# A change to a kernel

A Trainium2 kernel in Tile for eight cores. Each change is traced through the code before it is run; then its result is given, and at the end why.

## The inputs

From the reference program:

~~~python
kernel_name = 'mk_macaron_d1_jaxref_r4_64ac9c'
~~~

The reference program's inputs, by name, type and shape, before any split over the cores:

~~~text
L0_attn_x: bfloat16 [8, 512, 512]
L0_attn_Wq: bfloat16 [512, 512]
L0_attn_Wk: bfloat16 [512, 512]
L0_attn_Wv: bfloat16 [512, 512]
L0_attn_Wo: bfloat16 [512, 512]
L0_ffn_w_gate_up: bfloat16 [4096, 512]
L0_ffn_w_proj: bfloat16 [512, 2048]
~~~

## The kernel

This version passes the check below.

~~~python
from concourse import mybir
import concourse.bass as bass
from concourse.libnrt import PhysicalAddress, get_dma_mask_from_physical, logical_to_physical_core_id
AX = ("core_a", "core_b", "hbm")
GROUPS = [list(range(8))]
def input_shard_spec():
    return {
        "L0_attn_x": (AX, None, None),
        "L0_ffn_w_gate_up": (AX, None),
        "L0_ffn_w_proj": (None, AX),
    }
def kernel(tc, ins, outs):
    nc = tc.nc
    bf, f32, u16 = mybir.dt.bfloat16, mybir.dt.float32, mybir.dt.uint16
    A, AF, X = mybir.AluOpType, mybir.ActivationFunctionType, mybir.AxisListType.X
    out = outs[0]
    from contextlib import ExitStack
    with ExitStack() as st:
        cp = st.enter_context(tc.sbuf_pool(name="cp", bufs=1))
        wk = st.enter_context(tc.sbuf_pool(name="wk", bufs=2))
        zp = st.enter_context(tc.sbuf_pool(name="zp", bufs=8))
        pp_ = st.enter_context(tc.sbuf_pool(name="pp", bufs=4))
        hp_ = st.enter_context(tc.sbuf_pool(name="hp", bufs=3))
        mm = st.enter_context(tc.psum_pool(name="mm", bufs=3))
        at = st.enter_context(tc.psum_pool(name="at", bufs=2))
        tpp = st.enter_context(tc.psum_pool(name="tpp", bufs=1))
        sst = ExitStack()
        sp = sst.enter_context(tc.sbuf_pool(name="sp", bufs=1))
        wnp = sst.enter_context(tc.sbuf_pool(name="wnp", bufs=2))
        wgu = sp.tile([128, 4, 512], bf, name="wgu")
        gsrc = ins["L0_ffn_w_gate_up"].rearrange("(a p) d -> p a d", p=128)
        xt = cp.tile([128, 4, 512], bf, name="xt")
        xsrc = ins["L0_attn_x"][0].rearrange("(a p) d -> p a d", p=128)
        wpj = sp.tile([128, 4, 256], bf, name="wpj")
        nc.sync.dma_start(out=wgu[:, 0, :], in_=gsrc[:, 0, :])
        nc.scalar.dma_start(out=xt[:, 0:2, :], in_=xsrc[:, 0:2, :])
        nc.sync.dma_start(out=wgu[:, 1:4, :], in_=gsrc[:, 1:4, :])
        nc.scalar.dma_start(out=wpj[:], in_=ins["L0_ffn_w_proj"].rearrange("(a p) h -> p a h", p=128))
        nc.sync.dma_start(out=xt[:, 2:4, :], in_=xsrc[:, 2:4, :])
        ident = cp.tile([128, 128], bf, name="ident")
        nc.gpsimd.memset(ident[:], 1.0)
        nc.gpsimd.affine_select(out=ident[:], in_=ident[:], pattern=[[1, 128]], compare_op=A.is_equal, fill=0.0, base=0, channel_multiplier=-1)
        mhalf = cp.tile([128, 1], f32, name="mhalf")
        nc.gpsimd.memset(mhalf[:], -0.5)
        ones = cp.tile([128, 1], bf, name="ones")
        nc.gpsimd.memset(ones[:], 1.0)
        smask = cp.tile([128, 256], f32, name="smask")
        nc.gpsimd.memset(smask[:], 0.0)
        nc.gpsimd.affine_select(out=smask[:], in_=smask[:], pattern=[[1, 256]], compare_op=A.is_ge, fill=1e30, base=0, channel_multiplier=-1)
        nc.gpsimd.affine_select(out=smask[:], in_=smask[:], pattern=[[-1, 256]], compare_op=A.is_ge, fill=1e30, base=128, channel_multiplier=1)
        col = cp.tile([128, 2], f32, name="col")
        nc.gpsimd.memset(col[:], -0.25)
        for r in range(4):
            nc.gpsimd.memset(col[32 * r : 32 * r + 16, 1:2], 0.0)
        nc.gpsimd.tensor_scalar(col[:, 0:1], col[:, 1:2], -1.0, -0.25, A.mult, A.add)
        qsel = (col[:, 0:1], col[:, 1:2])
        guw = [cp.tile([128, 8, 4, 128], bf, name=f"guw{p}") for p in range(4)]
        wpw = [cp.tile([128, 8, 512], bf, name=f"wpw{p}") for p in range(2)]
        mine = [sp.tile([128, 512], bf, name=f"mine{p}") for p in range(6)]
        def quant(w4, wq):
            def v(x):
                return x.rearrange("p (a g) e -> p a g e", a=4)
            def bc(x):
                return x.rearrange("p (a g) -> p a g", a=4).unsqueeze(3).to_broadcast([128, 4, 2, 64])
            s = wnp.tile([128, 8], f32, name="q_s")
            nc.vector.tensor_reduce(s[:].rearrange("p (a g) -> p a g", a=4), w4, X, A.add, apply_absolute_value=True)
            ab = wnp.tile([128, 8, 64], bf, name="q_ab")
            nc.vector.tensor_scalar(v(ab[:].bitcast(u16)), w4.bitcast(u16), 0x7FFF, None, A.bitwise_and)
            sc = wnp.tile([128, 8], bf, name="q_sc")
            nc.vector.tensor_scalar(sc[:], s[:], 1.0 / 64, 1e-8, A.mult, A.max)
            th = wnp.tile([128, 8], bf, name="q_th")
            nc.vector.tensor_scalar(th[:], sc[:], 0.5, None, A.mult)
            yield
            sg = wnp.tile([128, 8, 64], bf, name="q_sg")
            nc.vector.scalar_tensor_tensor(v(sg[:].bitcast(u16)), w4.bitcast(u16), 0x8000, bc(sc[:].bitcast(u16)), A.bitwise_and, A.bitwise_or)
            yield
            nc.vector.tensor_tensor(v(ab[:]), v(ab[:]), bc(th[:]), A.is_gt)
            nc.vector.tensor_tensor(wq[:], ab[:], sg[:], A.mult)
            yield
        wT = {}
        wn = {}
        def wd(n, behind=True):
            wT[n] = cp.tile([128, 4, 512], bf, name="t" + n)
            wn[n] = wnp.tile([128, 4, 512], bf, name="n" + n, tag="wn")
            if behind:
                nc.gpsimd.memset(wn[n][:, 0, 0:1], 0.0)
            nc.sync.dma_start(out=wn[n][:], in_=ins["L0_attn_" + n].rearrange("(a p) d -> p a d", p=128))
        def wt(n, a):
            tp = at.tile([128, 4, 128], bf, name="tpw", tag="S")
            for k in range(4):
                nc.tensor.transpose(tp[:, k, :], wn[n][:, a, k * 128 : k * 128 + 128], ident[:])
            nc.scalar.copy(wT[n][:, :, a * 128 : a * 128 + 128], tp[:])
        cst = ExitStack()
        cc = cst.enter_context(tc.collective(replica_groups=GROUPS, shared_outs=[g[:] for g in guw] + [w[:] for w in wpw], sems=6))
        def ln_stats(src):
            stt = wk.tile([128, nc.vector.BN_STATS_DIM], f32, name="ln_s")
            nc.vector.bn_stats(stt[:], src)
            mv = wk.tile([128, 2], f32, name="ln_mv")
            nc.vector.bn_aggr(mv[:], stt[:])
            rs = wk.tile([128, 1], f32, name="ln_r")
            nc.gpsimd.tensor_scalar(rs[:], mv[:, 1:2], 1e-5, None, A.add)
            nc.gpsimd.tensor_tensor(rs[:], rs[:], mhalf[:], A.pow)
            return mv, rs
        def ln_norm(src, tag="ln_x", stats=None):
            mv, rs = stats or ln_stats(src)
            xn = wk.tile([128, 512], bf, name="ln_x", tag=tag)
            eng = nc.vector if stats else nc.gpsimd
            eng.tensor_scalar(xn[:], src, mv[:, 0:1], rs[:], A.subtract, A.mult)
            return xn
        def ln_T(xn, dst):
            tp = mm.tile([128, 4, 128], bf, name="tpl", tag="mm")
            for k in range(4):
                nc.tensor.transpose(tp[:, k, :], xn[:, k * 128 : k * 128 + 128], ident[:])
            with tc.high_priority(offset=200):
                nc.scalar.copy(dst[:], tp[:])
        xnT = [cp.tile([128, 4, 128], bf, name=f"xnT{q}") for q in range(4)]
        xaT = [cp.tile([128, 4, 128], bf, name=f"xaT{q}") for q in range(4)]
        xbT = [cp.tile([128, 4, 128], bf, name=f"xbT{q}") for q in range(4)]
        wqs = {}
        def quantise(p):
            wqs[p] = wnp.tile([128, 8, 64], bf, name="q_w")
            w = wgu[:, p, :] if p < 4 else wpj[:, :, (p - 4) * 128 : (p - 3) * 128]
            yield from quant(w.rearrange("p (a g e) -> p a g e", e=64, a=4) if p < 4 else w.rearrange("p a (g e) -> p a g e", e=64), wqs[p])
        def ship(p):
            tp = tpp.tile([128, 4, 128], bf, name="tp", tag="tp")
            wqf = wqs[p][:].rearrange("p g e -> p (g e)")
            for k in range(4):
                nc.tensor.transpose(tp[:, k, :], wqf[:, k * 128 : k * 128 + 128], ident[:])
            nc.scalar.copy(mine[p][:].rearrange("p (k h) -> p k h", k=4), tp[:])
            dst = guw[p][:].rearrange("p r k h -> p r (k h)") if p < 4 else wpw[p - 4][:]
            cc.remote_dma_broadcast_einops(dst, mine[p][:], remote_sem=cc.sems[p], repeat="R p f -> S p R f")
        def arrived(p):
            cc.wait_inc(cc.sems[p], 16, acquire=[guw[p][:] if p < 4 else wpw[p - 4][:]])
        x1 = cp.tile([128, 4, 512], f32, name="x1")
        y = cp.tile([128, 4, 512], bf, name="y")
        Q = [[cp.tile([128, 4, 128], bf, name=f"Q{v}{q}") for q in range(4)] for v in range(2)]
        K = [cp.tile([128, 4, 128], bf, name=f"K{q}") for q in range(4)]
        V = [cp.tile([128, 32, 17], bf, name=f"V{q}") for q in range(4)]
        for q in range(4):
            nc.gpsimd.memset(V[q][:, :, 16:17], 1.0)
        deferred = []
        def defer(n, fn):
            deferred.append([n, fn])
        def tick():
            for d in list(deferred):
                d[0] -= 1
                if d[0] <= 0:
                    deferred.remove(d)
                    d[1]()
        def ffn(q, xT, res, dst, nxt, silu=False):
            eps = (4 if silu else 16) * 1.1920929e-07
            h = hp_.tile([128, 16, 128], bf, name="h")
            sq = hp_.tile([128, 16, 128], bf, name="sq")
            for p in range(4):
                for c in (0, 2):
                    ps = mm.tile([128, 4, 128], f32, name="ps_gu", tag="mm")
                    for i, slot in enumerate((c, c + 1, c + 4, c + 5)):
                        for k in range(4):
                            nc.tensor.matmul(ps[:, i, :], guw[p][:, slot, k, :], xT[:, k, :], start=k == 0, stop=k == 3)
                    hs = slice(4 * p + c, 4 * p + c + 2)
                    g = wk.tile([128, 2, 128], f32, name="g")
                    with tc.high_priority(offset=200):
                        if silu:
                            nc.scalar.activation(g[:], ps[:, 0:2, :], AF.Silu)
                        else:
                            th = wk.tile([128, 2, 128], f32, name="th")
                            nc.scalar.activation(th[:], ps[:, 0:2, :], AF.Tanh, scale=0.5)
                            nc.vector.scalar_tensor_tensor(g[:], th[:], 1.0, ps[:, 0:2, :], A.add, A.mult)
                        nc.vector.tensor_tensor(h[:, hs, :], ps[:, 2:4, :], g[:], A.mult)
                    nc.gpsimd.tensor_tensor(sq[:, hs, :], h[:, hs, :], h[:, hs, :], A.mult)
                    yield
            iv = wk.tile([128, 1], f32, name="iv")
            if nxt is None and q == 3:
                ss = mm.tile([128, 1], f32, name="ss", tag="mm")
                for half in range(2):
                    ds = slice(half * 256, half * 256 + 256)
                    ps = mm.tile([128, 256], f32, name="ps_dn", tag="mm")
                    for i in range(16):
                        j = 2 * (i % 8) + i // 8
                        nc.tensor.matmul(ps[:], h[:, 4 * (j % 4) + j // 4, :], wpw[i // 8][:, i % 8, ds], start=i == 0, stop=i == 15)
                    if half == 0:
                        for j in range(16):
                            nc.tensor.matmul(ss[:], sq[:, j, :], ones[:], start=j == 0, stop=j == 15)
                        nc.vector.tensor_scalar(iv[:], ss[:], 1.0 / 512, eps, A.mult, A.add)
                        nc.gpsimd.tensor_tensor(iv[:], iv[:], mhalf[:], A.pow)
                    nc.vector.scalar_tensor_tensor(dst[:, q, ds], ps[:], iv[:], res[:, q, ds], A.mult, A.add)
                    yield
                send(3)
                send(4)
                return
            ps = mm.tile([128, 512], f32, name="ps_dn", tag="mm")
            for i in range(16):
                j = 2 * (i % 8) + i // 8
                nc.tensor.matmul(ps[:], h[:, 4 * (j % 4) + j // 4, :], wpw[i // 8][:, i % 8, :], start=i == 0, stop=i == 15)
                if i == 11:
                    ss = mm.tile([128, 1], f32, name="ss", tag="mm")
                    for j in range(16):
                        nc.tensor.matmul(ss[:], sq[:, j, :], ones[:], start=j == 0, stop=j == 15)
                    nc.vector.tensor_scalar(iv[:], ss[:], 1.0 / 512, eps, A.mult, A.add)
                    nc.gpsimd.tensor_tensor(iv[:], iv[:], mhalf[:], A.pow)
                if i % 4 == 3 and i < 15:
                    yield
            nc.vector.scalar_tensor_tensor(dst[:, q, :], ps[:], iv[:], res[:, q, :], A.mult, A.add)
            if nxt is None:
                defer(1, lambda: send(q))
            if nxt is not None:
                xn = ln_norm(dst[:, q, :])
                defer(5, lambda: ln_T(xn, nxt))
            yield
        def chain():
            yield from ffn(2, xnT[2], xt, x1, xaT[2])
            yield from ffn(3, xnT[3], xt, x1, xaT[3])
            for q in range(4):
                yield from ffn(q, xbT[q], x1, y, None)
        fgen = chain()
        def F(n=1):
            for _ in range(n):
                next(fgen, None)
                tick()
        def kq(q, n):
            ps = mm.tile([128, 4, 128], f32, name="ps_qk", tag="mm")
            for t in range(4):
                for k in range(4):
                    nc.tensor.matmul(ps[:, t, :], wT[n][:, k, t * 128 : t * 128 + 128], xaT[q][:, k, :], start=k == 0, stop=k == 3)
            with tc.high_priority(offset=200):
                if n == "Wk":
                    nc.scalar.copy(K[q][:], ps[:])
                else:
                    nc.vector.tensor_scalar(Q[0][q][:], ps[:], qsel[0], None, A.mult)
                    nc.scalar.activation(Q[1][q][:], ps[:], AF.Copy, scale=qsel[1])
        def vv(q):
            ps = mm.tile([128, 512], f32, name="ps_v", tag="mm")
            for k in range(4):
                nc.tensor.matmul(ps[:], xaT[q][:, k, :], wT["Wv"][:, k, :], start=k == 0, stop=k == 3)
            with tc.high_priority(offset=200):
                nc.scalar.copy(V[q][:, :, 0:16], ps[:].rearrange("p (h d) -> p h d", d=16))
        P, PT, ao, nm, S = {}, {}, {}, {}, {}
        def kbs(q):
            return [q - 1, q] if q else [0]
        def scores(q, t):
            if t == 0:
                nm[q] = wk.tile([128, 32], f32, name="nm")
                ao[q] = wk.tile([128, 512], bf, name="ao")
            for i in range(2):
                S[i] = at.tile([128, 4, 256], f32, name=f"S{i}", tag="S")
            for v in range(2):
                for i, kb in enumerate(kbs(q)):
                    for r in range(4):
                        rs = slice(32 * r, 32 * r + 32)
                        nc.tensor.matmul(S[r // 2][:, 2 * (r % 2) + v, i * 128 : i * 128 + 128], Q[v][q][rs, t, :], K[kb][rs, t, :], start=True, stop=True, tile_position=(32 * r, 0))
        def softmax(q, t, hp):
            W = 128 * len(kbs(q))
            P[q, t, hp] = pp_.tile([128, 4, 256], bf, name="P")
            for hh in range(4):
                h = 8 * t + 4 * hp + hh
                m = nm[q][:, h : h + 1]
                Z = zp.tile([128, 256], f32, name="Z")
                nc.vector.tensor_tensor_reduce(
                    out=Z[:, 0:W], in0=S[hp][:, hh, 0:W], in1=smask[:, 256 - W : 256],
                    scale=1.0, scalar=3e38, op0=A.add, op1=A.min, accum_out=m,
                )
                nc.scalar.activation(P[q, t, hp][:, hh, 0:W], Z[:, 0:W], AF.Exp, bias=m, scale=-1.0)
        def trans(q, t, hp):
            nk = len(kbs(q))
            pt = tpp.tile([128, 8, 128], bf, name="pt", tag="tp")
            for hh in range(4):
                for i in range(nk):
                    nc.tensor.transpose(pt[:, hh * nk + i, :], P[q, t, hp][:, hh, i * 128 : i * 128 + 128], ident[:])
            PT[q, t, hp] = pp_.tile([128, 8, 128], bf, name="PT")
            eng = nc.vector.tensor_copy if hp == 0 or nk == 1 else nc.scalar.copy
            with tc.high_priority(offset=200):
                eng(PT[q, t, hp][:, 0 : 4 * nk, :], pt[:, 0 : 4 * nk, :])
        def values(q, t):
            nk = len(kbs(q))
            pv = mm.tile([128, 8, 17], f32, name="pv", tag="mm")
            for h8 in range(8):
                for i, kb in enumerate(kbs(q)):
                    nc.tensor.matmul(pv[:, h8, :], PT[q, t, h8 // 4][:, h8 % 4 * nk + i, :], V[kb][:, 8 * t + h8, :], start=i == 0, stop=i == nk - 1)
            with tc.high_priority(offset=200):
                rc = wk.tile([128, 8], f32, name="rc")
                nc.vector.reciprocal(rc[:], pv[:, :, 16])
                nc.vector.tensor_tensor(
                    ao[q][:, t * 128 : t * 128 + 128].rearrange("p (h d) -> p h d", d=16), pv[:, :, 0:16], rc[:].unsqueeze(2).to_broadcast([128, 8, 16]), A.mult
                )
        aT = {}
        def out_a(q):
            tp = mm.tile([128, 4, 128], bf, name="tpl", tag="mm")
            for k in range(4):
                nc.tensor.transpose(tp[:, k, :], ao[q][:, k * 128 : k * 128 + 128], ident[:])
            aT[q] = wk.tile([128, 4, 128], bf, name="aT")
            with tc.high_priority(offset=200):
                nc.scalar.copy(aT[q][:], tp[:])
        def out_b(q):
            ps = mm.tile([128, 512], f32, name="ps_o", tag="mm")
            for k in range(4):
                nc.tensor.matmul(ps[:], aT[q][:, k, :], wT["Wo"][:, k, :], start=k == 0, stop=k == 3)
            nc.vector.tensor_tensor(x1[:, q, :], ps[:], x1[:, q, :], A.add)
            xn = ln_norm(x1[:, q, :], "ln_xb")
            defer(4, lambda: ln_T(xn, xbT[q]))
        f0 = ffn(0, xnT[0], xt, x1, xaT[0], silu=True)
        f1 = ffn(1, xnT[1], xt, x1, xaT[1], silu=True)
        order = iter((f0, f0, f1, f1) * 4)
        def u(n=1):
            for _ in range(n):
                next(next(order))
        def run(g):
            for _ in g:
                pass
        with tc.manual_schedule(engines={mybir.EngineType.PE, mybir.EngineType.Pool, mybir.EngineType.DVE, mybir.EngineType.Activation}):
            wd("Wq", False)
            run(quantise(0))
            lst = [ln_stats(xt[:, 0, :]), ln_stats(xt[:, 1, :])]
            ship(0)
            wd("Wk")
            for q in range(2):
                ln_T(ln_norm(xt[:, q, :], stats=lst[q]), xnT[q])
            for i in range(4):
                wt("Wq", i)
            run(quantise(1))
            ship(1)
            run(quantise(2))
            arrived(0)
            u(2)
            ship(2)
            g3, g4, g5 = quantise(3), quantise(4), quantise(5)
            next(g3)
            u()
            next(g3)
            u()
            next(g3)
            next(g4)
            arrived(1)
            u()
            wt("Wk", 0)
            next(g4)
            u()
            ship(3)
            next(g4)
            next(g5)
            u()
            wt("Wk", 1)
            next(g5)
            u()
            ship(4)
            next(g5)
            arrived(2)
            u()
            wt("Wk", 2)
            u()
            ship(5)
            wd("Wv")
            wd("Wo")
            lst = [ln_stats(xt[:, 2, :])]
            u()
            wt("Wk", 3)
            lst.append(ln_stats(xt[:, 3, :]))
            u()
            n2 = ln_norm(xt[:, 2, :], stats=lst[0])
            arrived(3)
            u()
            n3 = ln_norm(xt[:, 3, :], stats=lst[1])
            ln_T(n2, xnT[2])
            u()
            ln_T(n3, xnT[3])
            arrived(4)
            u()
            arrived(5)
            u()
        cst.close()
        with tc.manual_schedule(engines={mybir.EngineType.PE}):
            todo = [("Wv", i) for i in range(4)] + [("Wo", i) for i in range(4)]
            for f in (f0, f1):
                for _ in f:
                    tick()
                    if todo:
                        wt(*todo.pop(0))
            for w in todo:
                wt(*w)
        sst.close()
        evp = st.enter_context(tc.sbuf_pool(name="ev", bufs=1))
        rv = [evp.tile([128, 8, 512], bf, name=f"rv{i}") for i in range(3)] + [evp.tile([128, 8, 256], bf, name=f"rv{i}") for i in range(3, 5)]
        osrc = out.rearrange("b (a p) d -> p b a d", p=128)
        c2 = st.enter_context(tc.collective(replica_groups=GROUPS, shared_outs=[e[:] for e in rv], sems=5))
        pid = nc.sync.partition_id()
        def send(i):
            q, ds = (i, slice(0, 512)) if i < 3 else (3, slice((i - 3) * 256, (i - 2) * 256))
            src = y[:, q, ds]
            for arm in tc.SwitchCoreId([mybir.EngineType.Pool], n=256):
                lg = arm.logical
                r = lg % 8
                if r == 0:
                    if i == 0:
                        c2.wait_entry_barrier(synchronizes=[rv[0][:]])
                    inc = 0
                    for k in range(1, 8):
                        m = get_dma_mask_from_physical(logical_to_physical_core_id(lg - r + k, arm.node_id_4, trn_type="TRN2"), int(arm) % 128)
                        inc += bin(m).count("1")
                    c2.wait_inc(c2.sems[i], inc, acquire=[rv[i][:]])
                else:
                    dst = logical_to_physical_core_id(lg - r, arm.node_id_4, trn_type="TRN2")
                    pa = PhysicalAddress.from_phys(dst, node_id=arm.node_id_4)
                    m = get_dma_mask_from_physical(int(arm) % 128, dst)
                    c2.remote_dma(rv[i][:, r, :], src, remote_sem=c2.sems[i], pid=pa.pnc, routing_id=pa.rid, dma_engine_mask=m)
            with tc.If(pid == 0):
                nc.sync.dma_start(out=osrc[:, 1:8, q, ds], in_=rv[i][:, 1:8, :])
                nc.sync.dma_start(out=osrc[:, 0, q, ds], in_=src)
        with tc.manual_schedule(engines={mybir.EngineType.PE}):
            F(2)
            kq(0, "Wk")
            F()
            kq(0, "Wq")
            vv(0)
            F()
            qt = [(q, t) for q in range(4) for t in range(4)]
            for i in range(18):
                cur = qt[i] if i < 16 else None
                p1 = qt[i - 1] if 1 <= i < 17 else None
                p2 = qt[i - 2] if i >= 2 else None
                if cur:
                    scores(*cur)
                    softmax(*cur, 0)
                F()
                if cur:
                    softmax(*cur, 1)
                if p2:
                    values(*p2)
                if p1:
                    trans(*p1, 0)
                if cur and cur[0] < 3 and cur[1] >= 2:
                    kq(cur[0] + 1, "Wk" if cur[1] == 2 else "Wq")
                F()
                if p2 and p2[1] == 3:
                    out_a(p2[0])
                    F()
                if p1:
                    trans(*p1, 1)
                if p2 and p2[1] == 3:
                    out_b(p2[0])
                if cur and cur[0] < 3 and cur[1] == 2:
                    vv(cur[0] + 1)
                elif cur and cur[0] > 0:
                    F()
            F(100)
~~~

## The check

Each version is built for the chip and then run in the instruction-level simulator with its race detector on. The run must end, and the outputs must be finite and agree with the reference within bounds. A version can fail by a data race, a semaphore race, a deadlock, NaN or inf, wrong values, a read of memory that it has not written, or a refusal by the build. The simulator fills memory that was never written with NaN and refuses most reads of bytes that still belong to an earlier tile. Tile gives a tile its slot at its first write; tiles of one tag take their slots in the order in which the code first writes them, while other ready work may be reordered; a deadlock over slots is found when the kernel is built. The race detector takes semaphore waits and drains, with what follows from them, as order. Queue order serves between TensorE's matmuls and transposes, except in the row-tile case below; on another engine it does not order a compute instruction's write after an earlier compute instruction's read, whatever the distance. It also counts as data races, when nothing orders them, two engines on one PSUM bank and 32-partition quadrant, reads included; two matmuls from different row tiles of one tiling mode into one bank and quadrant; and two Pool instructions in which different Q7 cores both read or both write the same 16 partitions, the cores being counted from each operand's start partition. A wait on an engine's compute instruction covers its earlier compute instructions. Most reads of SBUF or PSUM bytes last written under another tensor's name are refused, padding included.

## Change 1, to the kernel above

~~~diff
--- before.py
+++ after.py
@@ -427,7 +427,7 @@
                 if p1:
                     trans(*p1, 0)
                 if cur and cur[0] < 3 and cur[1] >= 2:
-                    kq(cur[0] + 1, "Wk" if cur[1] == 2 else "Wq")
+                    kq(cur[0] + 1, "Wq" if cur[1] == 2 else "Wk")
                 F()
                 if p2 and p2[1] == 3:
                     out_a(p2[0])
@@ -438,6 +438,6 @@
                     out_b(p2[0])
                 if cur and cur[0] < 3 and cur[1] == 2:
                     vv(cur[0] + 1)
-                elif cur and cur[0] > 0:
+                elif cur:
                     F()
             F(100)
~~~

### Trace

1. Hunk one swaps the two `kq(cur[0] + 1, ...)` calls: at t=2 the Q projection is now made, at t=3 the K projection. It touches `Q[0]`, `Q[1]`, `K` and PSUM tag "mm". Hunk two drops the `cur[0] > 0` condition, so each q=0 trip without `vv` (t=0, 1, 3) calls one more `F()`. It touches the `fgen` stream, the `deferred` counters, and through them `xaT`, `xbT` and tag "mm".

2. Hunk one: does any reader meet K or Q before its writer? `scores(q+1, 0)` is the first reader of `Q[v][q+1]` and `K[q+1]`. It comes one trip after t=3, when both calls have been issued. `kbs(q)` names only q-1 and q, so no scores call of block q touches the new K. The tile shapes and the evacuating engines stay the same. For q+1=1, `xaT[1]` must be ready; step 4 counts that.

3. Length of one `ffn` block: the gate/up part yields 4 x 2 = 8 times. The down part yields at i=3, 7, 11, then once at the end, for 12 in all. `ffn(3, xnT[3], xt, x1, xaT[3])` has `nxt` not None, so it also takes this path. Thus `ffn(2)` fills F1 to F12 and `ffn(3)` fills F13 to F24. F25 resumes the ended block and begins `ffn(0, xbT[0], x1, y, None)`. Its first statements are matmuls with `xT[:, k, :]` from `xbT[0]`.

4. Does xaT hold? The 16 `u` steps leave four in each of f0 and f1. The deferral of f0, five ticks, expires on the last step of f1, so `xaT[0]` exists before the loop. That of f1 gets one tick there and expires at F4, before `kq(1)` at i=2. `ffn(2)` defers at F12 with count 5; ticks F12 to F16 bring `ln_T` for `xaT[2]` at F16. `ffn(3)` defers at F24 and lands at F28. These stay bound to F numbers.

5. Count of F with the change. Before the loop: F(2), F, F, which is 4. i=0: three, 7. i=1: three, 10. i=2 (0,2) takes `vv(1)`: two, 12. i=3: three, 15. i=4 (1,0): three, 18. `kq(2)` comes at i=6 after F23, past F16, so `xaT[2]` is safe. `kq(3)` falls at i=10, past F28.

6. Is `xbT[0]` written before F25 reads it? At i=5, p2 is (0,3): F19, F20, `out_a(0)`, F21, then `out_b(0)`, which does `defer(4, lambda: ln_T(xn, xbT[q]))`. The closing `F()` of that trip is F22 and leaves 3. At i=6, F23 leaves 2 and F24 leaves 1; `vv(2)` takes the place of a third F. At i=7 the first call is F25.

7. Inside that call the order is `next(fgen, None)` and then `tick()`. So F25 first issues the gate/up matmuls on `xbT[0]`, and only afterwards does the counter reach 0 and `ln_T` write `xbT[0]`. The tile comes from `cp` under its own name and has no earlier write. Without the change, `out_b(0)` precedes F19 and the tick of F22 writes the tile, three F before the reader. The three added calls use up exactly that margin.

8. Can scheduling repair it? The matmuls are traced before the write, so dependency tracking can only make the later write wait for the earlier read. PE is also under `manual_schedule`, which the code uses to keep its order. No printed line writes those bytes first.

9. The same happens later. `out_b(1)` at i=9 comes before F34, with its write in the tick of F37, while `ffn(1, xbT[1], ...)` begins in F37. `out_b(2)` at i=13 comes before F46, with its write in F49, where `ffn(2, xbT[2], ...)` begins. `x1[:, 0, :]` itself is updated by `out_b(0)` before its residual use, so that part holds.

10. Weighing: the swap of projections is harmless. The extra F calls put the first read of `xbT[0]` ahead of its only write, with certainty on every schedule. Since a tile gets its slot at first write, the read meets memory never written for it. A refusal while building is a weaker possibility, and NaN would be the consequence if the read were let through. The forecast is a read of unwritten memory.

Verdict before the run: it reads memory that it has not written, or goes out of bounds (chance of passing: 3 in 100).

### Result

The version read memory that it had not written, or went out of bounds.

~~~text
concourse.bass_interp.WorkerFailure: Worker process crashed during simulation: 1 (exit code 1), 2 (exit code 1), 3 (exit code 1), 4 (exit code 1), 5 (exit code 1), 6 (exit code 1), 7 (exit code 1), 8 (exit code 1)
Worker 1 raised RuntimeError: Attempt to read data for sbuf tensor xbT0_177 (id: 34) accessed memory that's uninitialized
(The other workers' errors are in this exception's `raised`, and on stderr.)
~~~

## Trying a fix

Steps 5 to 7 found it: `xbT0_177` is `xbT[0]`, read in F25 on workers 1 to 8 before that call's tick. Step 9 lists F37 and F49; `xbT[3]` slips alike at F61. Count 3 in `out_b` moves all four writes one tick earlier, keeping the added calls.

~~~diff
--- before.py
+++ after.py
@@ -297,5 +297,5 @@
             nc.vector.tensor_tensor(x1[:, q, :], ps[:], x1[:, q, :], A.add)
             xn = ln_norm(x1[:, q, :], "ln_xb")
-            defer(4, lambda: ln_T(xn, xbT[q]))
+            defer(3, lambda: ln_T(xn, xbT[q]))
         f0 = ffn(0, xnT[0], xt, x1, xaT[0], silu=True)
         f1 = ffn(1, xnT[1], xt, x1, xaT[1], silu=True)
~~~

With count 3 the writes come in the ticks of F24, F36, F48 and F60, and the readers begin in F25, F37, F49 and F61. At F36, F48 and F60 the transposes are traced just before a `send`, since their entry is older in `deferred`. Tag "mm" has then seen the finished `ps_dn` evacuated, so three slots should do. The main risk is a slot deadlock or a race from the shifted interleaving, which looks small. Chance of passing: 88 in 100.

The patched version passed the check.

The run confirms the count of 3: the read is accepted, and no race, slot deadlock or wrong value appeared; the patched version was not run on a chip. The patch cures the fault and keeps both hunks. It gives up one `F()` call of chain work between `ln_norm` and its transposes. It leaves no spare tick: one more `F()` call ahead of an `out_b` would bring the fault back for that block, since the write would then fall in the tick of the call that first reads the tile.

## Why change 1 failed

The rule comes from the code: the emission order of the Python calls decides which write a read can depend on. Nothing in `chain` asks whether `ln_T` has been emitted; before the change only the number of `F()` calls between `out_b` and the next block kept the order.

A chip would be harmed too: the matmuls would take whatever stale bytes lie in that SBUF slot, and the wrong values would reach `y`.

The trace in hindsight. The cause was right. Steps 6 and 7 decided it, and the passing run of the patched version, with both hunks kept, bears them out.

Step 9 holds on a recount: the first two calls of i=9 are F31 and F32, `out_a(1)` is followed by F33, and `out_b(1)` comes between F33 and F34. `out_b(2)` comes between F45 and F46. Step 9 leaves out the last block: `out_b(3)` comes between F57 and F58, so its write also fell in the call that first reads it. The failing run stopped at `xbT[0]` and does not show the later blocks.

The result settles step 10's doubt: the program was built, and the simulator refused the read.

To carry over. When a change adds or moves steps of a generator that interleaves with deferred calls, count the steps again and confirm that each deferred write is emitted before the step that first reads its tile, including whether the tick runs before or after the step.
